# A change to a kernel

A Trainium2 kernel in raw Bass. Each change is traced through the code before it is run; then its result is given, and at the end why.

## The inputs

From the reference program:

~~~python
kernel_name = 'mk_decoder_preln_d2_seqx_r4_65a980'
~~~

The reference program's inputs, by name, type and shape:

~~~text
x: float32 [32, 128, 256]
ctx_1024: float32 [32, 128, 256]
mask_SxS2_bk0: bool [128, 128]
L0_attn_Wqkv: float32 [256, 768]
L0_attn_bqkv: float32 [768]
L0_attn_Wout: float32 [256, 256]
L0_attn_bout: float32 [256]
L0_xattn_Wq: float32 [256, 256]
L0_xattn_bq: float32 [256]
L0_xattn_Wk: float32 [256, 256]
L0_xattn_bk: float32 [256]
L0_xattn_Wv: float32 [256, 256]
L0_xattn_bv: float32 [256]
L0_xattn_We: float32 [256, 512]
L0_xattn_be: float32 [256]
L0_ffn_gate_W: float32 [8, 256]
L0_ffn_gate_b: float32 [8]
L0_ffn_wi_W: float32 [1024, 256]
L0_ffn_wi_b: float32 [1024]
L0_ffn_wo_W: float32 [256, 1024]
L0_ffn_wo_b: float32 [256]
L0_ffn_lora_A: float32 [8, 4, 256]
L0_ffn_lora_B: float32 [8, 1024, 4]
L1_attn_W_query: float32 [16, 256, 16]
L1_attn_W_key: float32 [16, 256, 16]
L1_attn_W_val: float32 [16, 256, 16]
L1_attn_W_out: float32 [16, 16, 256]
L1_xattn_wq: float32 [256, 256]
L1_xattn_bq: float32 [256]
L1_xattn_wk: float32 [256, 256]
L1_xattn_bk: float32 [256]
L1_xattn_wv: float32 [256, 256]
L1_xattn_bv: float32 [256]
L1_xattn_wo: float32 [256, 256]
L1_xattn_bo: float32 [256]
L1_ffn_W_fc: float32 [1024, 256]
L1_ffn_ln_w: float32 [1024]
L1_ffn_ln_b: float32 [1024]
L1_ffn_W_proj: float32 [256, 1024]
~~~

## The kernel

This version passes the check below. Parts that the changes do not touch are left out, as marked.

~~~python
import numpy as np
import concourse.bass as bass
from concourse import mybir
from contextlib import ExitStack
FP32 = mybir.dt.float32
F32R = mybir.dt.float32r
BF16 = mybir.dt.bfloat16
U8 = mybir.dt.uint8
U32 = mybir.dt.uint32
ALU = mybir.AluOpType
ACT = mybir.ActivationFunctionType
AXX = mybir.AxisListType.X
P = 128
NB = 32
D = 256
KC = D // P
# ... lines 17 to 19 left out
H, DH = 16, 16
QH = 4
HV = 2
NQ = H // QH
STEPS = PAIR * NQ
# ... lines 25 to 31 left out
X_SEQS = 4
X_LOADS = NB // X_SEQS
MASKED = -4.0e9
def at_least(eng, sem, value):
    if not isinstance(value, int) or value > 0:
        eng.wait_ge(sem, value)
# ... lines 38 to 44 left out
class Names:
    def __init__(self, nc, ctx, stage, before=None):
        self.nc, self.ctx, self.stage, self.before = nc, ctx, stage, before
        self.sem_ctx, self.sems = ExitStack(), []
    def sb(self, name, shape, dt=FP32):
        return self.ctx.enter_context(self.nc.sbuf_tensor(f"{self.stage}_{name}", shape, dt))
    def ps(self, name):
        return self.ctx.enter_context(self.nc.psum_tensor(f"{self.stage}_{name}", [P, 512], FP32))
    def sem(self, name):
        handle = self.sem_ctx.enter_context(self.nc.semaphore(f"{self.stage}_{name}"))
        self.sems.append(handle)
        return handle
# ... lines 57 to 64 left out
def three_pass(pe, out, w_hi, w_lo, m_hi, m_lo, chunks, begins=True, ends=True):
    last = None
    for k in range(chunks):
        for n, (w, m) in enumerate(((w_hi, m_hi), (w_lo, m_hi), (w_hi, m_lo))):
            last = pe.matmul(out, w(k), m(k), start=(begins and k == 0 and n == 0), stop=(ends and k == chunks - 1 and n == 2))
    return last
class Constants:
    def __init__(self, nm, a):
# ... lines 73 to 78 left out
        self.loaded, self.ready, self.set_ok = nm.sem("consts_loaded"), nm.sem("consts_ready"), nm.sem("consts_set")
    def load(self, sp):
        for k, src in self.from_dram.items():
            sp.dma_start(self.tiles[k][:], src).then_inc(self.loaded, 16)
# ... lines 83 to 88 left out
    def prepare(self, dve):
# ... lines 90 to 92 left out
        dve.tensor_scalar(tiles["neg_ident_b"][:], tiles["ident"][:], -1.0, None, ALU.mult).then_inc(self.ready, 1)
def fill(pe, consts, bank, n):
    for _ in range(n):
        pe.matmul(bank[:, 0:P], consts["ones"][:], consts["ones"][:], start=True, stop=True, skip_group_check=True)
class GroupNorm:
    def __init__(self, sems, stage, x_res, consts, buffers, on_act=False):
        self.x_res, self.minus_half, self.eps = x_res, consts["minus_half"], consts["ln_eps"]
        self.ident = consts["ident"]
        self.stats, self.moments, self.mark, self.var_eps, self.rstd, self.xn, self.hi, self.lo, self.offset = buffers
        self.minus_one = consts["minus_one"]
        self.link, self.var_ok, self.rstd_ok, self.xn_ok, self.full, self.hi_ok, self.lo_ok = (
            sems.sem(f"{stage}_{n}") for n in ("ln_link", "var_ok", "rstd_ok", "xn_ok", "pt_full", "pt_hi", "pt_lo"))
        if on_act:
            self.offset_ok, self.minus_ok = sems.sem(f"{stage}_offset_ok"), sems.sem(f"{stage}_minus_ok")
    @staticmethod
    def buffers(nm, parity):
        return [nm.sb(f"{name}{parity}", shape, dt) for name, shape, dt in (
            ("stats", [P, PAIR, 6], FP32), ("moments", [P, PAIR, 2], FP32), ("ln_mark", [P, 1], FP32),
            ("var_eps", [P, PAIR], FP32), ("rstd", [P, PAIR], FP32), ("xn", [P, PAIR, D], FP32),
            ("xT_hi", [P, KC, TOK], F32R), ("xT_lo", [P, KC, TOK], F32R), ("offset", [P, PAIR], FP32))]
    def x(self, w, b):
        return self.x_res[:, w * PAIR + b, :] if isinstance(w, int) else \
            self.x_res[:, bass.ds(w * PAIR + b, 1), :].rearrange("p b d -> p (b d)")
    def x_group(self, w):
        return self.x_res[:, w * PAIR:(w + 1) * PAIR, :] if isinstance(w, int) else \
            self.x_res[:, bass.ds(w * PAIR, PAIR), :]
# ... lines 119 to 156 left out
    def act_high(self, act, w, bank, hi=None):
        act.wait_ge(self.full, w + 1)
        act.activation((self.hi if hi is None else hi)[:], chunked(bank), ACT.Copy).then_inc(self.hi_ok, 1)
# ... lines 160 to 163 left out
class Context:
    def __init__(self, sems, stage, ctx_dram, tiles):
        self.dram, self.tiles = ctx_dram, tiles
        self.loaded = [sems.sem(f"{stage}_cx_in{i}") for i in range(2)]
    def load(self, sp, w, parity):
        src = self.dram[:, w * PAIR:(w + 1) * PAIR, :] if isinstance(w, int) else self.dram[:, bass.ds(w * PAIR, PAIR), :]
        sp.dma_start(self.tiles[parity][:], src).then_inc(self.loaded[parity], 16)
    def act_high(self, act, w, parity, hi):
        act.wait_ge(self.loaded[parity], 16 * ((w // 2) + 1) if isinstance(w, int) else cx_count(w, parity))
        return act.activation(hi[:], self.tiles[parity][:], ACT.Copy)
    def pool_low(self, pool, parity, hi, lo):
        return pool.tensor_tensor(lo[:], self.tiles[parity][:], f32(hi[:]), ALU.subtract)
    def load_first(self, sp):
        for w in range(2):
            self.load(sp, w, w)
    def load_rest(self, sp, transposed):
        with sp.Fori(1, NG // 2) as i:
            for parity in range(2):
                sp.wait_ge(transposed, i * 2 + parity - 1)
                self.load(sp, i * 2 + parity, parity)
# ... lines 184 to 193 left out
class SplitWeights:
    def __init__(self, sems, stage):
        self.w_in, self.hi_ok, self.w_ok = (sems.sem(f"{stage}_{n}") for n in ("w_in", "w_hi_ok", "w_ok"))
        self.of, self.loads, self.pieces = stage, [], []
        self.first = NG - 2
    def load(self, sp):
        for dst, src in self.loads:
            sp.dma_start(dst, src).then_inc(self.w_in, 16)
    def wait_in(self, eng):
        eng.wait_ge(self.w_in, 16 * len(self.loads))
# ... lines 204 to 207 left out
    def high(self, act, i):
        raw, hi, _ = self.pieces[i]
        act.activation(hi, raw, ACT.Copy).then_inc(self.hi_ok, 1)
    def dve_piece(self, dve, i):
        raw, hi, lo = self.pieces[i]
        dve.wait_ge(self.hi_ok, i + 1)
        dve.tensor_tensor(lo, raw, f32(hi), ALU.subtract).then_inc(self.w_ok, 1)
    def prepare_act(self, act):
        for i in range(len(self.pieces)):
            self.act_piece(act, i)
    def prepare_dve(self, dve):
        for i in range(len(self.pieces)):
            self.dve_piece(dve, i)
# ... lines 221 to 223 left out
    def dve_slot(self, dve, slot, banks):
        if 1 <= slot <= len(self.pieces):
            self.dve_piece(dve, slot - 1)
# ... lines 227 to 233 left out
class AttentionWeights(SplitWeights):
    def __init__(self, sems, stage, arena, w_dram, rows, rope=False):
        super().__init__(sems, stage)
        self.w_dram, self.rows, self.rope = w_dram, rows, rope
        self.hi, self.lo = arena.sb([P, KC, 4 * D], F32R), arena.sb([P, KC, 4 * D], F32R)
        self.bias_cols = self.v_cols = self.row_o = self.q_mul = None
        if rows:
            self.bias_cols, self.v_cols, self.row_o = arena.sb([P, 4]), arena.sb([P, KC]), arena.sb([P, PAIR, D])
            self.q_mul = arena.sb([P, TOK])
        if rope:
            self.w_fold, self.w_ahead = sems.sem(f"{stage}_w_fold"), [sems.sem(f"{stage}_w_ahead{k}") for k in range(KC)]
# ... lines 245 to 250 left out
    def arrange(self, nm=None, turned=None):
        self.loads = [(self.raw[:, :, n * D:n * D + src.shape[2]], src) for n, src in self.w_dram]
        self.ahead = []
        into = {"bias_cols": self.bias_cols, "v_cols": self.v_cols, "row_o": self.row_o, "q_mul": self.q_mul}
        if self.rope:
            self.turned, self.bias_turned = turned, nm.sb("bias_turned", [P, 4])
            into.update({"w_turned": self.turned, "bias_turned": self.bias_turned})
        self.loads += [(into[k][:], src) for k, src in self.rows]
        if self.rope:
            dst, src = self.loads[0]
            first = [n for n, (k, _) in enumerate(self.rows) if k in ("w_turned", "bias_cols", "bias_turned")]
            rows = self.loads[len(self.w_dram):]
            turned_src = [src for k, src in self.rows if k == "w_turned"][0]
            self.ahead = [[(dst[:, k, 0:2 * D], src[:, k, 0:2 * D]), (self.turned[:, k, :], turned_src[:, k, :])] for k in range(KC)]
            self.ahead[0] += [rows[n] for n in first if self.rows[n][0] != "w_turned"]
            self.loads = [(dst[:, :, 2 * D:], src[:, :, 2 * D:])] + self.loads[1:len(self.w_dram)] + \
                [rows[n] for n in range(len(rows)) if n not in first]
        halves = [(k, slice(n * 2 * D, (n + 1) * 2 * D)) for n in range(2) for k in range(KC)]
        self.pieces = [(self.raw[:, k, cols], self.hi[:, k, cols], self.lo[:, k, cols]) for k, cols in halves]
    def load_ahead(self, sp):
        for k in range(KC):
            for dst, src in self.ahead[k]:
                sp.dma_start(dst, src).then_inc(self.w_ahead[k], 16)
    def fold(self, dve, turn_sign):
        new = self.raw[:, :, 0:2 * D].rearrange("p k (h e) -> p k h e", e=DH)
        turned = self.turned[:].rearrange("p k (h e) -> p k h e", e=DH)
        for k in range(KC):
            dve.wait_ge(self.w_ahead[k], 16 * len(self.ahead[k]))
            if k == 0:
                dve.scalar_tensor_tensor(self.bias_cols[:], self.bias_turned[:], turn_sign, self.bias_cols[:],
# ... lines 281 to 290 left out
class RoutedWeights(SplitWeights):
# ... lines 292 to 318 left out
    def dve_piece(self, dve, i):
        if self.pieces[i][2] is not None:
            if i < KC:
                dve.wait_ge(self.hi_ok, i + 1)
                dve.tensor_tensor(self.gate_parts[:, i, GA:], self.pieces[i][0][:, F:], f32(self.gate_parts[:, i, 0:GA]),
                                  ALU.subtract)
            super().dve_piece(dve, i)
            return
        low = slice(E * R, 2 * E * R)
        dve.wait_ge(self.hi_ok, i + 1)
        dve.tensor_tensor(self.b_parts[low, :], self.b[low, :], f32(self.b_parts[low, :]), ALU.subtract).then_inc(self.w_ok, 1)
class EntangledWeights(SplitWeights):
    def __init__(self, sems, stage, arena, a):
# ... lines 332 to 335 left out
        self.folded = sems.sem(f"{stage}_folded")
        self.first = NG - 1
        self.loads = [(self.raw[:, :, n * D:(n + 1) * D], a[f"L0_xattn_{k}"]) for n, k in enumerate(("Wq", "Wk", "Weq", "Wek", "Wv"))]
# ... lines 339 to 358 left out
    def split_high(self, act, banks, part):
        src, cols = self.parts(banks)[part]
        act.activation(self.hi[:, :, cols], src, ACT.Copy).then_inc(self.hi_ok, 1)
    def split_low(self, dve, banks, part):
        src, cols = self.parts(banks)[part]
        dve.wait_ge(self.hi_ok, part + 1)
# ... lines 365 to 376 left out
    def act_slot(self, act, slot, banks):
# ... lines 378 to 380 left out
        if slot in (STEPS - 3, STEPS):
            part = 1 if slot < STEPS else 2
            act.wait_ge(self.folded, part)
            self.split_high(act, banks, part)
# ... lines 385 to 393 left out
class TernaryWeights(SplitWeights):
    def __init__(self, sems, stage, arena, a, ones):
# ... lines 396 to 401 left out
        self.total_ok, self.level_ok, self.below_ok, self.quant_ok = (
            sems.sem(f"{stage}_{n}") for n in ("total_ok", "level_ok", "below_ok", "quant_ok"))
        self.loads = [(self.raw[0][:], a["L1_ffn_W_fc"]), (self.raw[1][:], a["L1_ffn_W_proj"]),
                      (self.gain[:], a["L1_ffn_ln_w"]), (self.offset[:], a["L1_ffn_ln_b"])]
    def stage(self, nm):
        self.first = NG - 5
# ... lines 408 to 411 left out
    def act_slot(self, act, slot, banks):
        if slot % 2 == 0 and slot // 2 < len(self.pieces):
            self.act_piece(act, slot // 2)
        if slot == (NG - self.first) * STEPS + 2:
# ... lines 416 to 453 left out
    def dve_slot(self, dve, slot, banks):
# ... lines 455 to 457 left out
        elif rest == 0 and 0 <= n < 2 * len(self.pieces):
            self.quantise(dve, n // 2, n % 2 == 1)
class AttentionLayer:
    def __init__(self, norm, wt, context=None, mask_dram=None, rope=False, k_bias=False, vo_bias=False):
        self.norm, self.wt, self.context, self.mask_dram = norm, wt, context, mask_dram
        self.cross, self.rope, self.k_bias, self.vo_bias = context is not None, rope, k_bias, vo_bias
        self.scaled_q = rope or self.cross
        self.xT_hi, self.xT_lo = [norm.hi, norm.hi], [norm.lo, norm.lo]
        self.kvT_hi, self.kvT_lo = self.xT_hi, self.xT_lo
def attention_stage(nc, name, before, layers, next_norm, consts, following, spare, raw=None, next_context=None, next_two=False,
                    x_dram=None, constants=None):
    nm = Names(nc, ExitStack(), name, before)
    sb, sem = nm.sb, nm.sem
    ident, ident_b, neg_ident_b, head_mask = (consts[k] for k in ("ident", "ident_b", "neg_ident_b", "head_mask"))
    N = NG * len(layers)
    first, second = layers[0], layers[1] if len(layers) > 1 else None
    rope, cross = first.rope, any(lay.cross for lay in layers)
    biased_layer = [lay for lay in layers if lay.vo_bias][0]
    probs = sb("probs", [P, STEPS, QH * P])
    if x_dram is not None:
        first.wt.stage(nm, probs[:, 0:KC, :])
# ... lines 479 to 482 left out
    if not first.cross:
        first.xT_hi[1], first.xT_lo[1] = sb("xT_hi_odd", [P, KC, TOK], F32R), sb("xT_lo_odd", [P, KC, TOK], F32R)
# ... lines 485 to 500 left out
    S2 = banks[0:NQ]
    S1 = banks[0:NQ - 1] + banks[NQ:]
    AV, FA, FB = nm.ps("AV"), nm.ps("FA"), nm.ps("FB")
    def next_banks():
        return FB, S1[NQ - 1], S1[0]
    if cross:
        crossed = [lay for lay in layers if lay.cross][0]
        mask_link = sem("mask_link")
        cx, cx_in = crossed.context.tiles, crossed.context.loaded
        cT_hi = spare.sb([P, KC, TOK], F32R)
        cT_lo = spare.sb([P, KC, TOK], F32R)
        mask_u8 = sb("mask_u8", [P, P], U8)
        keep = sb("keep", [P, P])
        any_kept = sb("any_kept", [P, 1])
        add_mask32 = sb("add_mask32", [P, P])
        add_mask = sb("add_mask", [P, QH, P], BF16)
        shifts = sb("shifts", [P, 4, QH, P], BF16)
# ... lines 518 to 524 stand in the diff
    q_full, q_taken, qhi_ok, qmhi_ok, qmlo_ok = (sem(n) for n in ("q_full", "q_taken", "qhi_ok", "qmhi_ok", "qmlo_ok"))
    km_ok = sem("km_ok")
    k_full, k_taken, khi_ok, klo_ok = (sem(n) for n in ("k_full", "k_taken", "khi_ok", "klo_ok"))
    v_full, v_free, out_full, out_free = sem("v_full"), sem("v_free"), sem("out_full"), sem("out_free")
    s1_full, max_ok, s2_full, exp_ok, av_full = (sem(n) for n in ("s1_full", "max_ok", "s2_full", "exp_ok", "av_full"))
    raw_ok, turned, inv_ok, otok_ok, back, ohi_ok, olo_ok = (
        sem(n) for n in ("raw_ok", "turned", "inv_ok", "otok_ok", "back", "ohi_ok", "olo_ok"))
# ... lines 532 to 534 left out
        for G in range(-2, 3):
# ... lines 536 to 543 left out
    def at(w):
        n = min(max(w // NG, 0), len(layers) - 1) if isinstance(w, int) else in_loop[0]
        return layers[n], w - n * NG
    def inside(w):
        return not isinstance(w, int) or 0 <= w < N
    def normed_here(w):
        return not isinstance(w, int) or (1 if x_dram is None else 0) <= w < N
    def is_first(w):
        return isinstance(w, int) and w == 0
    def of_next(w, n=0):
        return isinstance(w, int) and w == N + n and (n == 0 or next_two)
    def last_of(G):
        return isinstance(G, int) and G + 1 == N
    def at_first(G, n):
        return isinstance(G, int) and G == n
# ... lines 559 to 566 left out
    def slot_of(G, slot):
        since = G - (N - NG) - following.first if isinstance(G, int) else -1
        return since * STEPS + slot if since >= 0 else None
    def second_piece(G, b):
        return (G - 1) * PAIR + b if second is not None and isinstance(G, int) and G in (1, 2) else None
    with nc.Block() as block:
        @block.sync
# ... lines 574 to 580 stand in the diff
                    sp.dma_start(first.norm.x_res[:, part, :], x_dram[:, part, :]).then_inc(landed, 16)
                    if n == 0:
                        constants.load(sp)
                        first.wt.load_ahead(sp)
                first.wt.load(sp)
                for n in range(1, X_LOADS):
                    load_x(n)
                following.load(sp)
                next_context.load_first(sp)
            if second is not None:
                sp.dma_start(mask_u8[:], second.mask_dram).then_inc(mask_in, 16)
                second.wt.load(sp)
                second.context.load_first(sp)
                sp.wait_ge(second.wt.w_ok, len(second.wt.pieces))
                following.load(sp)
                second.context.load_rest(sp, ctx_full)
        @block.gpsimd
        def _(pool):
            for i in range(2):
                pool.memset(v_pad[i][:], 1.0).then_inc(zeroed, 1)
            if x_dram is not None:
                pool.wait_ge(constants.set_ok, 1)
            def add_bias(w):
                lay, n = at(w)
                pool.wait_ge(lay.norm.xn_ok, n + 1)
                if isinstance(n, int) and n == 0:
# ... lines 607 to 620 left out
            def half(G, b, parity):
                if inside(G) and at(G)[0].cross:
                    shift_step(G, b, NQ - 1)
                if b == 0 and inside(G) and at(G)[0].vo_bias:
# ... lines 625 to 627 left out
                if x_dram is not None and b == 1 and at_first(G, -1):
                    first.norm.pool_rstd(pool, 2)
                    first.norm.pool_offset(pool, 2)
                if b == 1 and inside(G + 4) and not (x_dram is not None and at_first(G, -2)):
                    lay, n = at(G + 4)
                    lay.norm.pool_rstd(pool, n)
                    if x_dram is not None:
                        lay.norm.pool_offset(pool, n)
                for n in range(1 + next_two):
                    if b == 0 and of_next(G + 3, n):
                        next_norm.pool_rstd(pool, n)
                if inside(G + b) and at(G + b)[0].cross:
                    for j in range(NQ - 1):
                        shift_step(G + b, 1 - b, j)
            def group(G, parity):
                if at_first(G, -2):
                    if x_dram is not None:
                        first.norm.pool_rstd(pool, 0)
                    first.norm.pool_rstd(pool, 1)
# ... lines 647 to 651 left out
        def _(act):
            if x_dram is None:
                first.wt.wait_in(act)
            def exp_step(G, b, j):
# ... lines 656 to 658 left out
                act.activation(probs[:, b * NQ + j, :], S2[j][:], ACT.Exp, scale=DH ** -0.5).then_inc(exp_ok, 1)
# ... lines 660 to 667 left out
            def plain_q(w):
# ... lines 669 to 671 left out
                act.activation(q32[:], chunked(FA), ACT.Copy).then_inc(q_taken, 1)
# ... lines 673 to 681 left out
            def high_k(w, par):
                act.wait_ge(k_taken if rope else k_full, w + 1)
                at_least(act, s2_full, (w - 1) * STEPS)
                lay = at(w)[0]
                if rope:
                    last = act.activation(k_hi[par][:], k32[:], ACT.Copy)
                elif lay.k_bias:
                    for c in range(KC):
                        last = act.activation(k_hi[par][:, c, :], FB[:, c * TOK:(c + 1) * TOK], ACT.Identity,
                                              bias=lay.wt.bias_cols[:, KC + c:KC + c + 1])
# ... lines 692 to 699 left out
            def take_v(w, par):
                act.wait_ge(v_full, w + 1)
                at_least(act, av_full, (w - 1) * STEPS)
                if is_first(w):
# ... lines 704 to 708 left out
            def second_weights(G, b):
                if second_piece(G, b) is not None:
                    second.wt.act_piece(act, second_piece(G, b))
            def takes_v(w):
                return x_dram is not None or at(w)[0].cross
            def first_half(G, parity):
# ... lines 715 to 720 stand in the diff
                        masked_q(G + 1, odd, 1)
                    else:
                        high_k(G + 1, odd)
# ... lines 724 to 738 stand in the diff
                    masked_k(0, odd, 1)
                    if takes_v(0):
                        take_v(0, odd)
                elif inside(G + 1):
                    if takes_v(G + 1):
                        take_v(G + 1, odd)
# ... lines 745 to 749 left out
                if inside(G + 1) and takes_v(G + 1) and not at_first(G, -1):
                    high_q(G + 1)
                piece(G, 2)
                if inside(G + 1) and not at_first(G, -1):
# ... lines 754 to 758 left out
            def second_half(G, parity):
# ... lines 760 to 763 left out
                if rope and inside(G + 1) and not at_first(G, -1):
                    masked_k(G + 1, odd, 1)
                if inside(G + 2) and not at(G + 2)[0].scaled_q:
                    plain_q(G + 2)
                for j in range(NQ):
                    if inside(G):
                        exp_step(G, 1, j)
                    if j == 1 and inside(G + 2) and at(G + 2)[0].cross:
                        act.wait_ge(ctx_full, at(G + 2)[1] + 1)
# ... lines 773 to 783 left out
                if x_dram is not None and inside(G + 3) and not at_first(G, -2):
                    first.norm.act_normalise(act, G + 3)
                piece(G, 7)
                second_weights(G, 1)
            def group(G, parity):
                if cross and at_first(G, 0):
                    act.wait_ge(setup_pe, 1)
                    for b in range(PAIR):
                        last = act.activation(crossed.wt.q_mul[:, b * P:(b + 1) * P], AV[:, 0:P], ACT.Copy)
                    last.then_inc(setup, 1)
                first_half(G, parity)
                second_half(G, parity)
            schedule(act, group)
        @block.vector
        def _(dve):
            def moments_of(w):
# ... lines 800 to 807 stand in the diff
                    dve.wait_ge(first.norm.link, n * LN_LINKS)
                    dve.wait_ge(first.norm.offset_ok, n - 2)
                lay.norm.dve_moments(dve, n)
            def normalise_x(w):
                lay, n = at(w)
                lay.norm.dve_normalise(dve, n)
            if x_dram is not None:
                constants.set(dve)
                moments_of(0)
                constants.prepare(dve)
            else:
                first.wt.wait_in(dve)
            def masks():
                dve.wait_ge(mask_in, 16)
                dve.tensor_copy(keep[:], mask_u8[:]).then_inc(mask_link, 1)
                dve.wait_ge(mask_link, 1)
                dve.tensor_reduce(any_kept[:], keep[:], AXX, ALU.max).then_inc(mask_link, 1)
                dve.tensor_scalar(add_mask32[:], keep[:], -1.0, -MASKED, ALU.add, ALU.mult).then_inc(mask_link, 1)
                dve.wait_ge(mask_link, 3)
                dve.tensor_scalar(add_mask32[:], add_mask32[:], any_kept[:], None, ALU.mult).then_inc(mask_link, 1)
                dve.wait_ge(mask_link, 4)
                for h in range(QH):
                    last = dve.tensor_copy(add_mask[:, h, :], add_mask32[:])
                last.then_inc(mask_link, 1)
            def max_step(G, b, j):
# ... lines 833 to 835 left out
                dve.tensor_reduce((cross_max if at(G)[0].cross else row_max)[:, j, :], S1[j][:].rearrange("p (h k) -> p h k", h=QH),
                                  AXX, ALU.max).then_inc(max_ok, 1)
            def normalise(B):
                dve.wait_ge(turned, B + 1)
                rows = AV[:].rearrange("p (h e) -> p h e", h=H)
                dve.reciprocal(inv_den[:], rows[:, :, DH:DH + 1]).then_inc(inv_ok, 1)
                at_least(dve, back, B)
                dve.wait_ge(inv_ok, B + 1)
                dve.tensor_tensor(o_tok[:], rows[:, :, 0:DH], inv_den[:].to_broadcast([P, H, DH]), ALU.mult).then_inc(otok_ok, 1)
# ... lines 845 to 847 left out
            def scaled(dst, wt, bank, first_col, taken):
                for c in range(KC):
                    last = dve.scalar_tensor_tensor(dst[:, c], bank[:, c * TOK:(c + 1) * TOK],
                                                    wt.bias_cols[:, first_col + c:first_col + c + 1], wt.q_mul[:],
                                                    op0=ALU.add, op1=ALU.mult)
                last.then_inc(taken, 1)
            def scaled_query(w):
                lay, n = at(w)
                dve.wait_ge(q_full, w + 1)
                if lay.cross and isinstance(n, int) and n == 0:
# ... lines 858 to 860 left out
                scaled(q32, lay.wt, FA, 0, q_taken)
            def scaled_key(w):
# ... lines 863 to 865 left out
                scaled(k32, at(w)[0].wt, FB, KC, k_taken)
# ... lines 867 to 871 left out
            def take_v(w, par):
                dve.wait_ge(v_full, w + 1)
                at_least(dve, av_full, (w - 1) * STEPS)
                if is_first(w):
                    dve.wait_ge(zeroed, 2)
                dve.tensor_copy(v_pad[par][:, :, :, 0:DH], per_head(FB, DH)).then_inc(v_free, 1)
            def low_k(w, par):
                dve.wait_ge(khi_ok, w + 1)
                at_least(dve, s2_full, (w - 1) * STEPS)
                lay = at(w)[0]
                if lay.k_bias:
                    for c in range(KC):
                        last = dve.scalar_tensor_tensor(k_lo[par][:, c, :], FB[:, c * TOK:(c + 1) * TOK],
                                                        lay.wt.bias_cols[:, KC + c:KC + c + 1], f32(k_hi[par][:, c, :]),
# ... lines 886 to 889 left out
            def add_output(G):
                dve.wait_ge(out_full, G + 1)
                lay, n = at(G)
# ... lines 893 to 895 left out
                dve.tensor_tensor(x, x, FA[:].rearrange("p (b d) -> p b d", b=PAIR), ALU.add).then_inc(out_free, 1)
# ... lines 897 to 904 left out
            def second_weights(G, b):
                if second_piece(G, b) is not None:
                    second.wt.dve_piece(dve, second_piece(G, b))
            def maxima(G, b, B, seq):
                if inside(G):
                    max_step(G, b, 0)
                if not isinstance(B, int) or 0 <= B < N * PAIR:
# ... lines 912 to 915 left out
            def first_half(G, parity):
# ... lines 917 to 919 left out
                piece(G, 0)
                if x_dram is None and at_first(G, -1):
                    low_k(0, odd)
                    first.norm.dve_low(dve, 1, FA, first.xT_hi[parity], first.xT_lo[parity])
                    moments_of(2)
                    for v in range(HV):
                        low_q(0, odd, v)
# ... lines 927 to 932 stand in the diff
                        low_k(G + 1, odd)
                        low_q(G + 1, odd, 1)
                for n in range(1 + next_two):
                    if of_next(G + 3, n):
                        dve.wait_ge(out_free, N - NG + n + 1)
                        next_norm.dve_moments(dve, n)
                if inside(G - 1):
                    normalise((G - 1) * PAIR + 1)
                piece(G, 1)
                if rope and inside(G + 1):
                    low_q(G + 1, odd, 1)
                if normed_here(G + 2) and not (x_dram is None and at_first(G, -1)):
# ... lines 945 to 952 stand in the diff
                if last_of(G):
                    next_norm.dve_low(dve, 0, FA)
                piece(G, 2)
                maxima(G, 1, (G - 1) * PAIR + 1, 1)
                piece(G, 3)
                second_weights(G, 0)
            def second_half(G, parity):
                odd = 1 - parity
                if inside(G):
                    max_step(G, 1, NQ - 1)
                if second is not None and at_first(G, NG - 2):
                    value_bias(S1[NQ - 1])
# ... lines 965 to 974 stand in the diff
                    normalise_x(1)
                early = inside(G + 2) and at(G + 2)[0].cross
                if early and inside(G + 3):
                    normalise_x(G + 3)
                if inside(G):
                    normalise(G * PAIR)
# ... lines 981 to 983 left out
                if early:
                    dve.wait_ge(ctx_hi, at(G + 2)[1] + 1)
                    dve.tensor_tensor(cT_lo[:], chunked(FB), f32(cT_hi[:]), ALU.subtract).then_inc(ctx_lo, 1)
                if x_dram is None and inside(G + 3) and not at_first(G, -2) and not early:
                    normalise_x(G + 3)
                if inside(G + 4) and not at_first(G, -2) and not early:
                    moments_of(G + 4)
                if of_next(G + 3):
                    next_norm.dve_normalise(dve, 0)
                if of_next(G + 2, 1):
                    next_norm.dve_normalise(dve, 1)
# ... lines 995 to 997 left out
                if not at_first(G, -1):
# ... lines 999 to 1001 left out
            def group(G, parity):
                if at_first(G, -2):
                    if x_dram is not None:
                        normalise_x(0)
                        first.wt.fold(dve, consts["turn_sign"][:])
# ... lines 1007 to 1011 left out
                if first.vo_bias and at_first(G, -1):
# ... lines 1013 to 1015 left out
        def _(pe):
# ... lines 1017 to 1021 left out
            def s2_pass(b, j, par, c, n):
# ... lines 1023 to 1025 left out
                pe.matmul(S2[j][:, c * HV * P:(c + 1) * HV * P], k[par][strip, c, tok],
                          q[par][strip, c, b].rearrange("p h t -> p (h t)"), start=(c == 0 and n == 0), stop=False,
                          skip_group_check=True)
            def maximum_scores(G, b):
                masked = at(G)[0].cross
                if second is not None and at_first(G, NG - 1) and b == 0:
                    pe.wait_ge(vo_added, PAIR)
                if at_first(G, N - 4) and b == 1:
# ... lines 1034 to 1059 left out
            def shift_scores(G, b):
                made, n = at(G)[0].cross, at(G)[1]
                for j in range(NQ):
# ... lines 1063 to 1066 left out
                    for h in range(QH):
                        part = S2[j][:, h * P:(h + 1) * P]
                        if made:
                            last = pe.matmul(part, shifts[:, j, h, :], ident_b[:], start=False, stop=h == QH - 1,
                                             skip_group_check=True)
                        else:
                            last = pe.matmul(part, row_max[:, j, h:h + 1].to_broadcast([P, P]), neg_ident_b[:],
# ... lines 1074 to 1102 left out
            def transposes(w):
                lay, n = at(w)
                at_least(pe, out_free, w - 3)
                at_least(pe, q_taken, w)
                lay.norm.pe_transpose(pe, n, FA)
            def next_transposes():
                pe.wait_ge(out_free, N - 2)
                next_norm.pe_transpose(pe, 0, FA)
            def context_transposes(w, par):
                n = at(w)[1]
                at_least(pe, v_free, w)
                pe.wait_ge(cx_in[par], 16 * ((n // 2) + 1) if isinstance(n, int) else cx_count(n, par))
# ... lines 1115 to 1119 left out
            def queries(w, par):
                lay, n = at(w)
                pe.wait_ge(lay.norm.lo_ok, n + 1)
                if isinstance(n, int) and n == 0:
                    lay.wt.wait_split(pe, KC)
                project(FA, lay.wt, WQ, lay.xT_hi[par], lay.xT_lo[par]).then_inc(q_full, 1)
            def keys(w, par):
                lay, n = at(w)
                if lay.cross:
# ... lines 1129 to 1132 left out
            def values(w, par):
                lay, n = at(w)
                pe.wait_ge(k_free, w + 1)
                if isinstance(n, int) and n == 0:
# ... lines 1137 to 1146 left out
            def value_bias(bank):
                wt = biased_layer.wt
                wt.wait_in(pe)
                for k in range(KC):
                    for n, part in enumerate((wt.hi, wt.lo)):
                        last = pe.matmul(bank[:, 0:D], wt.v_cols[:, k:k + 1].to_broadcast([P, P]), f32(part[:, k, WO]),
                                         start=(k == 0 and n == 0), stop=(k == KC - 1 and n == 1))
                last.then_inc(vo_full, 1)
            def output(G):
                wt = at(G)[0].wt
                pe.wait_ge(olo_ok, (G + 1) * PAIR)
                pe.wait_ge(q_taken, min(G + 4, N) if isinstance(G, int) else G + 4)
                if isinstance(G, int) and G + 3 >= N:
                    pe.wait_ge(out_free, G)
                if last_of(G + 1):
                    pe.wait_ge(next_norm.lo_ok, 1)
                for b in range(PAIR):
                    last = three_pass(pe, FA[:, b * D:(b + 1) * D], lambda k: o_hi[:, b, k, :],
                                      lambda k: o_lo[:, b, k, :], lambda k: wt.hi[:, k, WO],
                                      lambda k: wt.lo[:, k, WO], KC)
                last.then_inc(out_full, 1)
            def piece(G, slot):
                if slot_of(G, slot) is not None:
                    free = (v_free, N), (max_ok, step(G, slot // NQ, NQ)), (exp_ok, N * STEPS - 3)
# ... lines 1171 to 1190 stand in the diff
                if inside(G + 1):
                    values(G + 1, odd)
                if inside(G):
                    maximum_scores(G, 1)
                if inside(G - 1):
# ... lines 1196 to 1202 stand in the diff
                    if at_first(G, 0):
                        pe.wait_ge(setup if cross else vo_added, 1 if cross else PAIR)
                    weighted_values(G, 0, parity)
                piece(G, 3)
            def second_half(G, parity):
                late = inside(G) and at(G)[0].cross
                if inside(G):
                    scores(G, 1, parity)
                    turn(G * PAIR)
                if second is not None and at_first(G, NG - 2):
# ... lines 1213 to 1216 left out
                turned_context = inside(G + 2) and at(G + 2)[0].cross
                if late and turned_context:
# ... lines 1219 to 1221 left out
                if not late and turned_context:
# ... lines 1223 to 1233 left out
                if first.vo_bias and at_first(G, -1):
                    value_bias(AV)
                if cross and at_first(G, -1):
                    allowed_rows()
                if inside(G):
                    weighted_values(G, 1, parity)
                piece(G, 7)
            def group(G, parity):
                first_half(G, parity)
# ... lines 1243 to 1249 stand in the diff
    nm.end()
    return nm
class Normed:
    def __init__(self, nm, norm, next_norm, bank):
        self.norm, self.next, self.bank, self.lo_ok = norm, next_norm, bank, norm.lo_ok
        self.hi, self.lo = [norm.hi, nm.sb("xT_hi_odd", [P, KC, TOK], F32R)], [norm.lo, nm.sb("xT_lo_odd", [P, KC, TOK], F32R)]
    def own(self, w):
        return not isinstance(w, int) or 0 < w + 1 < NG
    def of_next(self, w):
        return self.next is not None and isinstance(w, int) and w + 1 == NG
    def pe_transpose(self, pe, w):
# ... lines 1261 to 1264 left out
        elif self.of_next(w):
            self.next.pe_transpose(pe, 0, self.bank)
    def act_high(self, act, w, parity, used, per_group=1):
        if self.own(w):
            at_least(act, used, w * per_group)
            self.norm.act_high(act, w + 1, self.bank, self.hi[1 - parity])
        elif self.of_next(w):
            self.next.act_high(act, 0, self.bank)
    def dve_low(self, dve, w, parity):
        if self.own(w):
            self.norm.dve_low(dve, w + 1, self.bank, self.hi[1 - parity], self.lo[1 - parity])
        elif self.of_next(w):
# ... lines 1277 to 1287 left out
def next_pieces(w, following):
    if not isinstance(w, int) or following is None or w < NG - 5:
        return range(0)
    return range(min(w - NG + 5, len(following.pieces)), min(w - NG + 6, len(following.pieces)))
def takes_moments(w):
    return not isinstance(w, int) or 1 < w + 2 < NG
def has_norm(w):
    return not isinstance(w, int) or 1 < w + 2 < NG
def starts(w):
    return isinstance(w, int) and w == 0
def first_of_next(w):
    return isinstance(w, int) and w + 2 == NG
def second_of_next(w):
    return isinstance(w, int) and w + 1 == NG
def in_stage(w):
    return not isinstance(w, int) or 0 <= w < NG
def after_last(w):
    return isinstance(w, int) and w == NG
def entangled_stage(nc, name, before, norm, next_norm, consts, context, wt, following, front):
    nm = Names(nc, ExitStack(), name, before)
    sb, sem = nm.sb, nm.sem
    PT, ENT, VT, VTOK, SC, PP, OUT = (nm.ps(n) for n in ("PT", "ENT", "VT", "VTOK", "SC", "PP", "OUT"))
    ln = Normed(nm, norm, next_norm, PT)
# ... lines 1311 to 1319 left out
    c_hi, c_lo = sem("c_hi"), sem("c_lo")
    ent_full, ent_ok, vt_full, vt_ok = sem("ent_full"), sem("ent_ok"), sem("vt_full"), sem("vt_ok")
    vtok_full, vtok_ok, sc_full, top_ok, shift_ok = (sem(n) for n in ("vtok_full", "vtok_ok", "sc_full", "top_ok", "shift_ok"))
    exp_ok, inv_ok, pp_full, pp_ok, out_full, out_ok = (sem(n) for n in ("exp_ok", "inv_ok", "pp_full", "pp_ok", "out_full", "out_ok"))
    with nc.Block() as block:
        @block.sync
        def _(sp):
            following.load(sp)
            context.load_rest(sp, c_lo)
        @block.gpsimd
        def _(pool):
            def window(w, parity):
                if has_norm(w):
                    norm.pool_rstd(pool, w + 2)
                if first_of_next(w):
                    next_norm.pool_rstd(pool, 0)
                if second_of_next(w):
                    next_norm.pool_rstd(pool, 1)
# ... lines 1338 to 1344 left out
        def _(act):
            def window(w, parity):
# ... lines 1347 to 1356 left out
                ln.act_high(act, w, parity, vt_full)
                if in_stage(w + 1):
                    at_least(act, vt_full, w)
                    context.act_high(act, w + 1, 1 - parity, cT_hi[1 - parity]).then_inc(c_hi, 1)
# ... lines 1361 to 1385 left out
        def _(dve):
            def window(w, parity):
# ... lines 1388 to 1398 left out
                if first_of_next(w):
                    dve.wait_ge(out_ok, 1)
                    next_norm.dve_moments(dve, 0)
                if second_of_next(w):
                    dve.wait_ge(out_ok, 2)
                    next_norm.dve_moments(dve, 1)
# ... lines 1405 to 1407 left out
                if first_of_next(w):
                    next_norm.dve_normalise(dve, 0)
                if second_of_next(w):
                    next_norm.dve_normalise(dve, 1)
# ... lines 1412 to 1420 left out
                for i in next_pieces(w, following):
                    following.dve_piece(dve, i)
            windows(dve, window)
        @block.tensor
        def _(pe):
            def window(w, parity):
# ... lines 1427 to 1434 left out
                if after_last(w):
                    following.wait_split(pe)
                    pe.wait_ge(next_norm.lo_ok, 1)
                    front.pe_gate(pe, 0, next_norm.hi, next_norm.lo)
                if not starts(w):
                    ln.pe_transpose(pe, w)
                if in_stage(w):
                    hi, lo, chi, clo = ln.hi[parity], ln.lo[parity], cT_hi[parity], cT_lo[parity]
                    if isinstance(w, int) and w == 0:
# ... lines 1444 to 1457 left out
                if in_stage(w - 1):
                    pe.wait_ge(exp_ok, w)
                    at_least(pe, pp_ok, w - 1)
                    for b in range(PAIR):
                        last = pe.transpose(PP[:, b * P:(b + 1) * P], probs[:, b, :], consts["ident"][:])
# ... lines 1463 to 1481 left out
                if in_stage(w):
                    pe.wait_ge(vt_ok, w + 1)
                    at_least(pe, vtok_ok, w)
                    for b in range(PAIR):
                        for c in range(KC):
                            last = pe.transpose(VTOK[:, b * D + c * P:b * D + (c + 1) * P],
                                                vT[:, c, b * P:(b + 1) * P], consts["ident"][:])
# ... lines 1489 to 1492 left out
class RoutedFront:
    LINKS = 11
    def __init__(self, nm, wt, ident):
        ER = E * R
        sb, sem = nm.sb, nm.sem
        self.wt, self.ident, self.RT = wt, ident, nm.ps("RT")
# ... lines 1499 to 1506 left out
        self.gate_full, self.gated_ok, self.rt_full, self.link, self.low_ok, self.lt_full, self.lt_ok = (
            sem(n) for n in ("gate_full", "gated_ok", "rt_full", "link", "low_ok", "lt_full", "lt_ok"))
# ... lines 1509 to 1562 left out
def routed_stage(nc, name, before, norm, next_norm, consts, wt, front, following):
    FC = F // P
    nm = Names(nc, ExitStack(), name, before)
    sb, sem = nm.sb, nm.sem
# ... lines 1567 to 1575 left out
    biased = sem("biased")
    hb_full, relu_ok, hhi_ok, hlo_ok, out_full, out_ok = (sem(n) for n in ("hb_full", "relu_ok", "hhi_ok", "hlo_ok", "out_full", "out_ok"))
    HALVES = FC // 2
    with nc.Block() as block:
        @block.sync
        def _(sp):
            following.load(sp)
        @block.gpsimd
        def _(pool):
# ... lines 1585 to 1596 left out
        def _(act):
# ... lines 1598 to 1623 left out
        def _(dve):
# ... lines 1625 to 1653 left out
        def _(pe):
# ... lines 1655 to 1695 left out
def ternary_stage(nc, name, before, norm, consts, wt, out_dram, spare, gain_dram, next_norm=None):
# ... lines 1697 to 1700 left out
    sb, sem = nm.sb, nm.sem
# ... lines 1702 to 1715 left out
    gain_in, sums_full, sums_ok, biased = sem("gain_in"), sem("sums_full"), sem("sums_ok"), sem("biased")
    hb_full, gelu_ok, hs_link, hvar_ok, hrstd_ok, scaled_ok = (
        sem(n) for n in ("hb_full", "gelu_ok", "hs_link", "hvar_ok", "hrstd_ok", "scaled_ok"))
    zt_full, yhi_ok, ylo_ok, out_full, centred_ok, out_ok, stored = (
        sem(n) for n in ("zt_full", "yhi_ok", "ylo_ok", "out_full", "centred_ok", "out_ok", "stored"))
# ... lines 1721 to 1725 left out
    with nc.Block() as block:
        @block.sync
        def _(sp):
            sp.dma_start(gain_row[:], gain_dram).then_inc(gain_in, 16)
            def store(w):
                sp.wait_ge(out_ok, w + 1)
                dst = out_dram[:, w * PAIR:(w + 1) * PAIR, :] if isinstance(w, int) else \
                    out_dram[:, bass.ds(w * PAIR, PAIR), :]
                sp.dma_start(dst, norm.x_group(w)).then_inc(stored, 16)
            with sp.Fori(0, NG) as w:
                store(w)
            sp.wait_ge(stored, 16 * NG)
        @block.gpsimd
        def _(pool):
# ... lines 1740 to 1753 left out
            def window(w, parity):
# ... lines 1755 to 1762 left out
                if in_stage(w):
# ... lines 1764 to 1767 left out
                    pool.tensor_tensor(h_var[:], h_moments[parity][:, :, 1], consts["ln_eps"][:], ALU.add).then_inc(hvar_ok, 1)
                    pool.wait_ge(hvar_ok, w + 1)
                    pool.tensor_tensor(h_rstd[parity][:], h_var[:], consts["minus_half"][:], ALU.pow).then_inc(hrstd_ok, 1)
# ... lines 1771 to 1773 left out
        def _(act):
# ... lines 1775 to 1801 left out
        def _(dve):
# ... lines 1803 to 1855 left out
        def _(pe):
# ... lines 1857 to 1881 left out
            def contract(w, parts, parity):
# ... lines 1883 to 1886 left out
                for k in range(2 * parts[0], 2 * parts[-1] + 2):
                    part = k // 2
                    if k % 2 == 0:
                        pe.wait_ge(ylo_ok, w * PARTS + part + 1)
# ... lines 1891 to 1929 left out
def decoder(nc, a, out):
    with ExitStack() as ctx:
        nm = Names(nc, ctx, "all")
        x_res = nm.sb("x_res", [P, NB, D])
        constants = Constants(nm, a)
        consts = constants.tiles
# ... lines 1936 to 1957 left out
        done = attention_stage(nc, "a0", None, first_layer, norms[1], consts, L0_xattn, spare(), next_context=contexts[0], next_two=True,
                               x_dram=a["x"], constants=constants)
# ... lines 1960 to 2039 left out
~~~

## The check

Each version is built for the chip and then run in the instruction-level simulator with its race detector on. The run must end, and the outputs must be finite and agree with the reference within bounds. A version can fail by a data race, a semaphore race, a deadlock, NaN or inf, wrong values, a read of memory that it has not written, or a refusal by the build. The simulator fills memory that was never written with NaN and refuses most reads of bytes that still belong to an earlier tile.

## Change 1, to the kernel above

~~~diff
--- before.py
+++ after.py
@@ -518,7 +518,8 @@
         cross_max = sb("cross_max", [P, 4, QH])
         ctx_full, ctx_hi, ctx_lo, shift_ok = sem("ctx_full"), sem("ctx_hi"), sem("ctx_lo"), sem("shift_ok")
         crossed.kvT_hi, crossed.kvT_lo = [cT_hi, cT_hi], [cT_lo, cT_lo]
-    x_first, x_second, x_rest, mask_in = (sem(n) if (n == "mask_in") == cross else None for n in ("x_first", "x_second", "x_rest", "mask_in"))
+    x_first, x_second, x_third, x_fourth, x_rest, mask_in = (
+        sem(n) if (n == "mask_in") == cross else None for n in ("x_first", "x_second", "x_third", "x_fourth", "x_rest", "mask_in"))
     zeroed, setup, setup_pe = sem("zeroed"), sem("setup"), sem("setup_pe")
     vo_full, vo_added = sem("vo_full"), sem("vo_added")
     biased = sem("biased")
@@ -574,7 +575,8 @@
         def _(sp):
             def load_x(n):
                 part = slice(n * X_SEQS, (n + 1) * X_SEQS)
-                sp.dma_start(first.norm.x_res[:, part, :], x_dram[:, part, :]).then_inc(x_rest, 16)
+                landed = x_third if n == 1 else x_fourth if n == 2 else x_rest
+                sp.dma_start(first.norm.x_res[:, part, :], x_dram[:, part, :]).then_inc(landed, 16)
             if x_dram is not None:
                 for n, landed in enumerate((x_first, x_second)):
                     part = slice(n * PAIR, (n + 1) * PAIR)
@@ -715,6 +717,15 @@
                 odd = 1 - parity
                 if inside(G - 1):
                     raw_heads((G - 1) * PAIR + 1)
+                if normed_here(G + 2):
+                    lay, n = at(G + 2)
+                    lay.norm.act_high(act, n, FA, lay.xT_hi[parity])
+                    if x_dram is not None and is_first(G + 2):
+                        first.wt.prepare_act(act)
+                        first.wt.wait_in(act)
+                        act.wait_ge(constants.ready, 1)
+                if last_of(G):
+                    next_norm.act_high(act, 0, FA)
                 piece(G, 0)
                 if inside(G + 1):
                     if rope:
@@ -724,15 +735,6 @@
                 for j in range(NQ):
                     if inside(G):
                         exp_step(G, 0, j)
-                    if j == 1 and normed_here(G + 2):
-                        lay, n = at(G + 2)
-                        lay.norm.act_high(act, n, FA, lay.xT_hi[parity])
-                        if x_dram is not None and is_first(G + 2):
-                            first.wt.prepare_act(act)
-                            first.wt.wait_in(act)
-                            act.wait_ge(constants.ready, 1)
-                    if j == 1 and last_of(G):
-                        next_norm.act_high(act, 0, FA)
                 if at_first(G, -1):
                     high_q(0)
                     masked_k(0, odd, 0)
@@ -800,8 +802,10 @@
                 lay, n = at(w)
                 if x_dram is not None and isinstance(w, int) and w < 2:
                     dve.wait_ge(x_first if w == 0 else x_second, 16)
+                elif x_dram is not None and isinstance(w, int) and w < 6:
+                    dve.wait_ge(x_third if w < 4 else x_fourth, 16)
                 elif x_dram is not None and isinstance(w, int):
-                    dve.wait_ge(x_rest, 16 * (X_LOADS - 1))
+                    dve.wait_ge(x_rest, 16 * (X_LOADS - 3))
                 if lay is not first:
                     dve.wait_ge(out_free, n + 1)
                 if x_dram is not None and (not isinstance(n, int) or n > 2):
@@ -927,6 +931,10 @@
                 elif inside(G + 1):
                     if rope:
                         scaled_key(G + 1)
+                        if at_first(G, -1):
+                            for i in range(KC, 2 * KC):
+                                first.wt.dve_piece(dve, i)
+                            first.wt.wait_in(dve)
                         low_q(G + 1, odd, 0)
                     else:
                         low_q(G + 1, odd, 0)
@@ -945,8 +953,8 @@
                     lay, n = at(G + 2)
                     lay.norm.dve_low(dve, n, FA, lay.xT_hi[parity], lay.xT_lo[parity])
                     if x_dram is not None and is_first(G + 2):
-                        first.wt.prepare_dve(dve)
-                        first.wt.wait_in(dve)
+                        for i in range(KC):
+                            first.wt.dve_piece(dve, i)
                         moments_of(1)
                     if x_dram is not None and at_first(G, -1):
                         moments_of(2)
@@ -965,10 +973,10 @@
                 piece(G, 4)
                 if x_dram is None and inside(G + 1) and not at(G + 1)[0].cross:
                     take_v(G + 1, odd)
+                if cross and at_first(G, -1):
+                    masks()
                 if at_first(G, -1):
                     maxima(0, 0, -PAIR, 0)
-                if cross and at_first(G, -1):
-                    masks()
                 if inside(G + 2) and at(G + 2)[0].scaled_q:
                     scaled_query(G + 2)
                 if x_dram is not None and at_first(G, -2):
@@ -1171,20 +1179,17 @@
                     following.pe_slot(pe, slot_of(G, slot), next_banks(), free)
             def first_half(G, parity):
                 odd = 1 - parity
-                late = inside(G) and at(G)[0].cross
+                if normed_here(G + 2):
+                    transposes(G + 2)
+                if last_of(G):
+                    next_transposes()
                 if inside(G):
                     scores(G, 0, parity)
                 if inside(G - 1):
                     turn((G - 1) * PAIR + 1)
                 piece(G, 0)
-                if late and normed_here(G + 2):
-                    transposes(G + 2)
                 if inside(G):
                     shift_scores(G, 0)
-                if not late and normed_here(G + 2):
-                    transposes(G + 2)
-                if last_of(G):
-                    next_transposes()
                 piece(G, 1)
                 if x_dram is None and at_first(G, -1):
                     fill(pe, consts, S2[0], 3)
@@ -1196,7 +1201,7 @@
                     turn_back((G - 1) * PAIR + 1)
                 piece(G, 2)
                 if at_first(G, -2):
-                    fill(pe, consts, S2[0], 11 if x_dram is not None else 5)
+                    fill(pe, consts, S2[0], 17 if x_dram is not None else 5)
                 if inside(G + 2):
                     queries(G + 2, parity)
                 if inside(G):
@@ -1243,7 +1248,7 @@
                 second_half(G, parity)
             if x_dram is not None:
                 pe.wait_ge(constants.set_ok, 1)
-                fill(pe, consts, S2[0], 22)
+                fill(pe, consts, S2[0], 13)
                 pe.wait_ge(constants.ready, 1)
             schedule(pe, group)
             fill(pe, consts, S2[3], 4)
~~~

### Trace

1. Hunks in order.
 - Semaphores: `x_third`, `x_fourth` added beside `x_first`, `x_second`, `x_rest`, `mask_in`.
 - SP `load_x(n)`: n=1 increments `x_third`, n=2 `x_fourth`, the others `x_rest`; destination `x_res`.
 - ACT `first_half`: `act_high(n, FA, xT_hi[parity])`, `prepare_act`, `wait_in(act)`, the wait on `constants.ready` and `next_norm.act_high` move from the `j == 1` exp slot to before `piece(G, 0)`.
 - DVE `moments_of`: waits `x_third` for w 2-3, `x_fourth` for w 4-5, `x_rest` at `16 * (X_LOADS - 3)` after that.
 - DVE `first_half`, rope: at G=-1, after `scaled_key(0)`, weight pieces KC..2KC-1 and `first.wt.wait_in(dve)`.
 - DVE at G=-2: only pieces 0..KC-1, and no `wait_in(dve)`.
 - DVE `second_half`: `masks()` before `maxima(0, 0, -PAIR, 0)`.
 - PE `first_half`: `transposes(G + 2)` and `next_transposes()` come first, bank FA.
 - PE fills: 11 to 17, and 22 to 13, bank S2[0].

2. Load counts. `X_LOADS = NB // X_SEQS` = 32/4 = 8. `range(1, X_LOADS)` gives n=1..7. n=1 raises `x_third` to 16, n=2 raises `x_fourth` to 16, and n=3..7 raise `x_rest` to 80 = 16*(8-3). Two first loads of PAIR sequences filling one X_SEQS block make PAIR 2. Windows 2,3 are then sequences 4-7 (n=1), windows 4,5 are 8-11 (n=2), and window 6 starts n=3. Each semaphore is waited at its full total, so no intermediate count is used. The name test `(n == "mask_in") == cross` creates the new ones whenever the stage is not crossed.

3. Is `x_rest` waited before a loop-indexed window? A non-int w takes no x wait. `moments_of(G + 4)` at G=2 is w=6, which takes `x_rest`. The printed `for G in range(-2, 3)` reaches G=2; its enclosing line is left out. If it governs this stage, the wait precedes the loop. This closes as far as printed.

4. FA under the early transposes. `transposes(w)` waits `out_free` ≥ w-3 and `q_taken` ≥ w. For G=5, w=7: `out_free` ≥ 4 covers outputs 0..3, and `q_taken` ≥ 7 covers queries 0..6. `output(4)` needs `q_taken` ≥ 8, meaning queries(7), which stands after these transposes. FA therefore alternates transposes(7), queries(7), output(4), each behind a semaphore. Last trip: `next_transposes` waits `out_free` ≥ N-2, and `output(N-2)` waits `next_norm.lo_ok` ≥ 1.

5. Can the early position deadlock? Its needs are `xn_ok` for G+2 (normalised in the second half of G-1, as `normalise_x(G+3)` or `act_normalise(act, G + 3)`), `q_taken` (query G+1 taken in the second half of G-1) and an output add of an earlier window. At G=-2, `normalise_x(0)` opens the DVE group. At G=-1, `normalise_x(1)` is in the DVE second half of -2. None of these printed producers sits behind the moved PE or ACT instruction. The exact slot of `add_output` is left out, so no cycle is shown.

6. Does ACT overwrite `xT_hi[parity]` too early? The old content is window G, last read by `values(G)` in PE group G-1. ACT waits `full` from transposes(G+2), issued on PE later. The Trainium skill (TensorE page) states that matmuls start and complete in program order, so `full` implies the reads are over. The crossed layer has a single buffer, read on PE only by its queries; queries(G+1) also precede. Closed.

7. `masks()` before `maxima(0, ...)`: it waits `mask_in`, whose DMA opens SP's `second` branch, then only its own `mask_link`. It writes keep, any_kept, add_mask32 and add_mask. No PE result is needed, so there is no cycle.

8. Weight pieces. `halves` orders pieces 0,1 as columns 0:2D for each k, and 2,3 as 2D:4D. `queries(0)` waits `wait_split(pe, KC)`, which the two pieces at G=-2 satisfy. Pieces 2,3 now come after `scaled_key(0)`, which depends on keys using columns of the first half. `values(0)` follows on PE; its wait under n == 0 is left out. Nothing in the printed lines ties keys to pieces 2,3.

9. The other half of the removed block: `first.wt.wait_in(dve)`. What did it protect on DVE? Pieces 2,3 are already behind `hi_ok`. `loads` also holds the rows other than `w_turned`, `bias_cols` and `bias_turned`. `into` lists `"q_mul": self.q_mul`. The crossed layer's q_mul is written by ACT (`crossed.wt.q_mul[...]` from AV), and only rope or crossed layers have `scaled_q`. The loaded q_mul is therefore the rope layer's, it is outside `ahead`, and its DMA increments `w_in`.

10. Who reads q_mul first? `scaled_query(0)` runs in the DVE second half at G=-2, since `inside(0)` and `scaled_q` hold. It calls `scaled(q32, lay.wt, FA, 0, q_taken)`, whose operand is `wt.q_mul[:]`. Then `scaled_key(0)` at G=-1 reads it again. The new `wait_in(dve)` stands after `scaled_key(0)`. Before the change it stood in the first half of -2, ahead of both.

11. Is there an indirect order? `scaled_query(0)` waits `q_full` ≥ 1. PE reached that through `lo_ok` ≥ 1 and `w_ok` ≥ KC. `w_ok` = 2 rests on DVE pieces 0,1, hence `hi_ok` ≥ 2. Those raw columns arrive on `w_ahead` and pass through the fold, not through `w_in`. ACT's `wait_in(act)` comes later than `hi_ok` = 2. `moments_of(1)` waits `x_second`, a different DMA issued earlier; the Trainium skill (DMA page) gives only the completion semaphore as an order between a transfer and its user. The lines of `scaled_query` after `if lay.cross and ... n == 0` are left out; the first is under a crossed guard, so that one does not serve rope. No printed line orders the q_mul DMA before this read.

12. Fills write S2[0] before any scores; their counts alter only timing.

13. Weighing. Steps 2 to 8 and 12 close or show no fault. Step 11 leaves a DVE read of q_mul against its DMA write with no ordering, first at window 0. Whether the bytes happen to have landed is a timing matter, but the race detector looks at order. The forecast is a data race, with residual doubt from the hidden waits in `scaled_query`.

Verdict before the run: it fails with a data race (chance of passing: 36 in 100).

### Result

The version failed with a data race.

~~~text
RaceCondition: Single-core race (core 0)
READ(all_odd_weights) without proper synchronization with prior op WRITE(all_odd_weights) that updates all_a0_w_in to 80, but this READ only waited on all_a0_w_in >= 0. The prior op is SDMA packets on HWDGE queue of SP (qSPDynamicHW) engines 0,1,2,3,4,5,6,7,8,9,10,11,12,13,14,15 (#15 on engine 0).
Prior Instruction I-67 :  SP DMACopy out=[dt.float32@all_odd_weights_set+518:[[1284, 128], [1, 256]]] in=[dt.float32@in_emb_set:[[256, 128], [1, 256]]] queue=qSPDynamicHW mode=Copy oob_is_err=True cce_op=AluOpType.bypass single_packet=False ant_dge_precooked=True  update:S[all_a0_w_in]+=16
Current Instruction I-1065 : DVE TensorScalarPtr wait:S[a0_q_full]>=1 out=[dt.float32@a0_q32_set:[[512, 128], [1, 256]]] in=[dt.float32@a0_FA_set:[[512, 128], [1, 256]], dt.float32@all_odd_weights_set:[[1284, 128], [1, 1]], dt.float32@all_odd_weights_set+518:[[1284, 128], [1, 256]]] op0=AluOpType.add reverse0=False op1=AluOpType.mult reverse1=False apply_transpose=False is_tensor_scalar_addr=False is_scalar_tensor_tensor=True is_tensor_tensor_scan=False negate_second_output=False 
~~~

## Trying a fix

Steps 9 to 11 found it: the write at `all_odd_weights_set+518` is the `q_mul` load, counted to 80 on `all_a0_w_in`; DVE I-1065 in `scaled_query(0)` waited only `a0_q_full` >= 1. The moved `wait_in(dve)` must precede that first reader.

~~~diff
--- before.py
+++ after.py
@@ -935,5 +935,4 @@
                             for i in range(KC, 2 * KC):
                                 first.wt.dve_piece(dve, i)
-                            first.wt.wait_in(dve)
                         low_q(G + 1, odd, 0)
                     else:
@@ -978,4 +977,6 @@
                 if at_first(G, -1):
                     maxima(0, 0, -PAIR, 0)
+                if x_dram is not None and at_first(G, -2):
+                    first.wt.wait_in(dve)
                 if inside(G + 2) and at(G + 2)[0].scaled_q:
                     scaled_query(G + 2)
~~~

DVE now waits for the full `w_in` total directly before `scaled_query(0)`, so this read and the later ones in `scaled_key` are ordered after the `q_mul` load. Only SP's unconditional loads raise that count, so no cycle arises. `moments_of(1)` and the split of the weight pieces keep their new places. The remaining risk is a second fault behind left-out lines, such as the storage of `raw`, which pieces 2 and 3 now read later. Chance of passing: 83 in 100.

The patched version passed the check.

The pass confirms that the moved wait orders the `q_mul` load before `scaled_query(0)` and that no second fault showed in the check; the patched version was not run on a chip. The patch cures the fault. It gives up part of the change: DVE now waits for every load on `w_in` in the second half of G=-2, not after `scaled_key(0)` at G=-1. No hunk was tested alone.

## Why change 1 failed

The rule comes from the code and the message: a DVE read of what a DMA wrote must be ordered after that DMA's completion, for example by DVE's own wait for its full completion count or through a semaphore from an engine that waited for it. Before the change, `first.wt.wait_in(dve)` in the first half of G=-2 protected the read.

A run on a chip could go wrong too: the Trainium skill's DMA page gives the completion semaphore as the ordering that a kernel author has, so stale scale values could be read (not run).

The trace in hindsight. The trace's forecast was right, and steps 9 to 11 decided it. Steps 3, 5 and 8 rested partly on left-out lines (the schedule, the slot of `add_output`, the wait in `values`), and step 11 on the hidden lines of `scaled_query`. The result settles the last: no wait on `w_in` ordered the read. The pass of the patched version, which moves one wait of change 1 and keeps its other lines, leaves no fault from the rest that the check could find. The trace named no second fault, and none showed.

To carry over. When a wait for a group of loads is moved later on an engine, list every buffer that the group fills and find each one's first read on that engine, and on any engine that is ordered after the loads only through it. Each of these reads must still be ordered after its load. Operands other than the moved weight pieces, such as a scale row, may have relied on the same wait.
